# A change to a kernel

A Trainium2 kernel in raw Bass. Each change is traced through the code before it is run; then its result is given, and at the end why.

## The inputs

From the reference program:

~~~python
kernel_name = 'mk_gps_d2_gnn_r8_07d691'
~~~

The reference program's inputs, by name, type and shape:

~~~text
x: float32 [2000, 256]
src: int32 [64000]
dst: int32 [64000]
edge_attr_128: float32 [64000, 128]
edge_attr_16: float32 [64000, 16]
edge_attr_4: float32 [64000, 4]
edge_weight: float32 [64000]
L0_gnn_w1: float32 [256, 64]
L0_gnn_b1: float32 [64]
L0_gnn_kw1: float32 [128, 32]
L0_gnn_kb1: float32 [32]
L0_gnn_kw2: float32 [32, 4160]
L0_gnn_kb2: float32 [4160]
L0_gnn_w2: float32 [64, 256]
L0_gnn_b2: float32 [256]
L0_gnn_g_in: float32 [256]
L0_gnn_be_in: float32 [256]
L0_gnn_m_in: float32 [256]
L0_gnn_v_in: float32 [256]
L0_gnn_g_msg: float32 [64]
L0_gnn_be_msg: float32 [64]
L0_gnn_m_msg: float32 [64]
L0_gnn_v_msg: float32 [64]
L0_gnn_g_upd: float32 [64]
L0_gnn_be_upd: float32 [64]
L0_gnn_m_upd: float32 [64]
L0_gnn_v_upd: float32 [64]
L0_gnn_g_out: float32 [256]
L0_gnn_be_out: float32 [256]
L0_gnn_m_out: float32 [256]
L0_gnn_v_out: float32 [256]
L0_mix_w_qkv: float32 [256, 768]
L0_mix_b_qkv: float32 [768]
L0_mix_kln_g: float32 [32]
L0_mix_kln_b: float32 [32]
L0_mix_vln_g: float32 [32]
L0_mix_vln_b: float32 [32]
L0_mix_w1: float32 [256, 256]
L0_mix_b1: float32 [256]
L0_mix_w2: float32 [256, 256]
L0_mix_b2: float32 [256]
L0_ffn_weight: float32 [256, 256]
L0_ffn_bias: float32 [256]
L1_gnn_W_up0: float32 [64, 64]
L1_gnn_W_up1: float32 [64, 64]
L1_gnn_M1: float32 [16, 64]
L1_gnn_M2: float32 [64, 64]
L1_gnn_M3: float32 [64, 64]
L1_gnn_M4: float32 [64, 256]
L1_gnn_W_lin0: float32 [64, 64]
L1_gnn_W_lin1: float32 [64, 64]
L1_gnn_Wsc0: float32 [64, 64]
L1_gnn_Wsc1: float32 [64, 64]
L1_gnn_Wc0: float32 [64, 5]
L1_gnn_Wc1: float32 [64, 4]
L1_gnn_WB0: float32 [64, 64]
L1_gnn_WB1: float32 [64, 64]
L1_gnn_gamma0: float32 [64]
L1_gnn_beta0: float32 [64]
L1_gnn_gamma1: float32 [64]
L1_mix_Wqkv: float32 [1536, 256]
L1_mix_Wout: float32 [256, 512]
L1_mix_bout: float32 [256]
L1_ffn_attention_mask: float32 [8, 1, 1, 512]
L1_ffn_wr: float32 [256, 1]
L1_ffn_br: float32 [1]
L1_ffn_w1: float32 [256, 1024]
L1_ffn_b1: float32 [1024]
L1_ffn_w2: float32 [1024, 256]
L1_ffn_b2: float32 [256]
~~~

## The kernel

This version passes the check below. Parts that the changes do not touch are left out, as marked.

~~~python
from contextlib import ExitStack
import concourse.bass as bass
from concourse import mybir
F32 = mybir.dt.float32
I32 = mybir.dt.int32
F32R = mybir.dt.float32r
BF16 = mybir.dt.bfloat16
ALU = mybir.AluOpType
ACT = mybir.ActivationFunctionType
AX = mybir.AxisListType
P = 128
N, D, E = 2000, 256, 64000
NT = (N + P - 1) // P
NPAD = NT * P
LAST = N - (NT - 1) * P
ET = E // P
WIN = 8
NW = N + WIN
H = 64
# ... lines 20 to 23 left out
NB = QT // QB
XT_ = QT + 2
CH = H + 1 + KH
# ... lines 27 to 31 left out
ETP = 512
# ... lines 33 to 40 stand in the diff
OCT = 8 * P
NSLOT = 3
NCH = 500
EPS = 1e-5
SMALL = 1720
NA = 2
ARENA = 32256
RING = 7744
SEL = N // 2 - 1
RSQ0 = 1597463040
class Area:
    def __init__(self, tensor, start, end):
        self.tensor, self.at, self.end = tensor, start, end
    def take(self, n):
        a = self.at
        self.at += n
        assert self.at <= self.end, (self.at, self.end)
        return self.tensor[:, a:a + n]
def build(nc, A, out):
    ctx = ExitStack()
    with ctx:
        def sb(name, cols, dt=F32, parts=P):
# ... lines 63 to 65 left out
        arena = sb("arena", ARENA)
        ring = sb("ring", RING)
        XT = sb("XT", 2 * NPAD)[:, :].rearrange("p (k n) -> p k n", k=2)
        src = sb("src", ET, I32)
# ... lines 70 to 80 left out
        ps = ctx.enter_context(nc.psum_tensor("ps", [P, 8, 512], F32))
        sm = Area(small, 0, SMALL)
        ident = sm.take(P)
# ... lines 84 to 104 left out
        boc = sm.take(2)
        bvec = sm.take(2)
        l1v = sm.take(6).rearrange("p (v c) -> p v c", v=3)
        mvo = sm.take(4).rearrange("p (k s) -> p k s", k=2)
        sto = sm.take(2 * 4 * 6).rearrange("p (k c s) -> p k c s", k=2, c=4)
        ss = sm.take(2)
        nrm = sm.take(2)
        osc = sm.take(2)
        obi = sm.take(2)
        brc = sm.take(1)
        fb1 = sm.take(8)
# ... lines 116 to 122 stand in the diff
        def cols(off, k=2):
            return arena[:, off:off + k * NPAD].rearrange("p (k n) -> p k n", k=k)
        YT = cols(0)
        ROW = rows(4096)
        YROW = rows(8192)
# ... lines 128 to 130 left out
        MT = arena[0:H, 16384:16384 + NPAD]
# ... lines 132 to 150 left out
        AFT = r0.take(2 * 160).rearrange("p (b e) -> p b e", b=2)
# ... lines 152 to 167 left out
        wkv1 = a2.take(2048).rearrange("p (k c) -> p k c", k=2)
        GM1 = a2.take(512).rearrange("p (g c) -> p g c", g=2)
# ... lines 170 to 180 left out
        K1 = [ring[:, 6720:7232], arena[:, 29824:30336]]
        VN1 = ring[:, 7232:7744]
# ... lines 183 to 189 stand in the diff
        SS = a3.take(3 * 8 * 32).rearrange("p (o s k w) -> p o s k w", o=3, s=8, k=4)
        OH = a3.take(8 * WIN).rearrange("p (s w) -> p s w", s=8)
# ... lines 192 to 194 left out
        R3 = a3b.take(OCT // 2)
# ... lines 196 to 216 stand in the diff
        fw2 = r4.take(2048).rearrange("p (m c) -> p m c", m=8)
        OUTR = XT.rearrange("p k n -> p (k n)").rearrange("p (t d) -> p t d", d=D)
        junk = XT[:, 0, 0:N]
        mtab = nc.dram_tensor("mtab", [NPAD, H], F32, kind="Internal").ap()
        utab = nc.dram_tensor("utab", [NPAD, D], F32, kind="Internal").ap()
        lod = nc.dram_tensor("lod", [ET], F32, kind="Internal").ap()
        S = {n: sem(n) for n in (
            "s_zero", "s_idx", "s_bnl", "s_const", "s_x0", "s_x1", "s_x2", "s_w0", "s_lod", "s_lo", "s_npass", "s_dve", "s_span",
            "s_bnvar", "s_bnstd", "s_bn", "s_lt", "s_msg", "s_mt", "s_mtr", "s_mrow", "s_mtab",
            "s_wc", "s_kv", "s_kvc", "s_mx", "s_vstd", "s_kvt", "s_kvm", "s_A", "s_Am",
            "s_G", "s_Gm", "s_bv", "s_bvm", "s_h1", "s_h1e", "s_mm", "s_moe", "s_mo",
            "s_e", "s_relu", "s_tr", "s_rc", "s_mask", "s_seg", "s_oc", "s_aff", "s_ae", "s_con", "s_conc",
# ... lines 229 to 237 left out
        rowT, row, lnvar, lnstd, lny, colT, col, xtd = lnr
# ... lines 239 to 241 left out
        g1l = [sem(f"g1l{k}") for k in range(NSLOT)]
        block = ctx.enter_context(nc.Block())
        NLOAD = {}
        def fills(n, of, slots):
            return len(range(n % slots, of, slots))
# ... lines 247 to 255 left out
        def _(sp):
# ... lines 257 to 272 left out
            ld(mask32, A["mask32"], "s_const")
# ... lines 274 to 280 stand in the diff
                           (w2m.rearrange("p k c -> p (k c)"), "w2m"), (W2S.rearrange("p q j -> p (q j)"), "W2S"),
# ... lines 282 to 288 left out
            sp.dma_start(LO[:, :], lod.rearrange("(a n) -> a n", a=1).broadcast_to([P, ET])).then_inc(S["s_lo"], 16)
            sp.wait_ge(S["s_mrow"], 2)
            sp.dma_start(mtab.rearrange("(t p) h -> p t h", p=P), MROW).then_inc(S["s_mtab"], 16)
            npass = vload(sp)
            sp.wait_ge(colT[0], 8)
            with sp.Fori(0, npass) as j:
# ... lines 295 to 297 left out
                for k in range(3):
                    sp.wait_ge(eal[k], (j + 1) * fills(k, QT, 3) * 16)
                    sp.sem_inc(S["s_step"], 1)
            sp.wait_ge(S["s_ue"], 4)
            for d_, n_ in ((wkv1.rearrange("p k c -> p (k c)"), "wkv1"), (wq1.rearrange("p k c -> p (k c)"), "wq1"),
                           (woT.rearrange("p k c -> p (k c)"), "woT"), (bu.rearrange("p k c -> p (k c)"), "bu"),
                           (m1, "m1"), (m2, "m2"), (m3, "m3"), (m4, "m4"), (mask64, "mask64")):
# ... lines 305 to 311 stand in the diff
            sp.dma_start(shv.rearrange("p t k -> p (t k)"), A["sh"]).then_inc(S["s_utab"], 16)
# ... lines 313 to 317 left out
            with sp.Fori(0, npass) as j:
                sp.wait_ge(S["s_mlp"], j * MLPS + 9)
                sp.sem_inc(S["s_step"], 1)
                with sp.Fori(0, RBS) as i:
                    for k in range(3):
                        sp.wait_ge(S["s_mlp"], j * MLPS + 9 * i + 3 * k + 1)
                        for h in range(2):
                            sp.dma_start(RBF[h * H:h * H + 16, k, :],
                                         A["rbf"][bass.ds((3 * i + k) * 32 + 16 * h, 16), :]).then_inc(rbl[k], 16)
# ... lines 327 to 337 left out
        def _(pool):
# ... lines 339 to 349 left out
            with pool.Fori(0, npass) as j:
                for n in range(NQ):
# ... lines 352 to 363 stand in the diff
                if v:
                    for i in range(NT // 2):
                        act.wait_ge(rowT[v], i + 1)
                        act.activation(ROW[:, 2 * i:2 * i + 2, :].rearrange("p t d -> p (t d)"),
                                       ps[:, 4 + i % 4, :], ACT.Copy).then_inc(row[v], 1)
                act.wait_ge(lnvar[v], 1)
                act.activation(std, var, ACT.Sqrt).then_inc(lnstd[v], 1)
            def cols_out(v):
                for i in range(NT // 2):
                    c, k = divmod(i, 2)
                    act.wait_ge(colT[v], i + 1)
                    act.activation(YT[:, k, 512 * c:512 * c + 512], ps[:, i % 4, :], ACT.Copy).then_inc(col[v], 1)
# ... lines 376 to 477 left out
            for i in range(NT // 2):
                act.wait_ge(S["s_up"], i + 1)
                act.activation(UPR[:, 2 * i:2 * i + 2, :].rearrange("p t d -> p (t d)"), ps[:, 4 + i % 4, :],
                               ACT.Copy).then_inc(S["s_upr"], 1)
# ... lines 482 to 485 left out
            def collect(j, n, par):
                act.wait_ge(S["s_seg1"], j * NQ + n + 3)
                act.wait_ge(S["s_turn"], j * (NQ + 1) + n + 1)
                act.activation(EV[:, par, :], ps[:, 4, 0:D], ACT.Copy).then_inc(S["s_ev"], 1)
            def squares(u):
                for h in range(8):
                    q = act.activation(SQ1[:, 64 * h:64 * h + 64], ps[:, 6, 64 * h:64 * h + 64], ACT.Square,
# ... lines 493 to 522 stand in the diff
            act.sem_inc(S["s_ev"], 2)
            act.sem_inc(S["s_v1n"], 1)
            with act.Fori(0, npass) as j:
                for at, layer_ in enumerate((0, 1, 2, 0, 1, 0)):
                    silu(j, at, layer_)
                for o in range(NO):
                    silu(j, 3 * o + 6, 2)
# ... lines 530 to 571 stand in the diff
            def to_rows(v):
# ... lines 573 to 581 stand in the diff
                                              XT[:, k, (2 * i + t) * P:(2 * i + t + 1) * P], ident)
                    tr.then_inc(rowT[v], 1)
            def to_cols(v):
                for i in range(NT // 2):
                    c, k = divmod(i, 2)
                    pe.wait_ge(lny[v], 4 * c + 4)
                    if i >= 4:
                        pe.wait_ge(col[v], i - 3)
                    for t in range(4):
                        tr = pe.transpose(ps[:, i % 4, t * P:(t + 1) * P], YROW[:, 4 * c + t, k * P:(k + 1) * P], ident)
                    tr.then_inc(colT[v], 1)
            pe.wait_ge(S["s_const"], 16 * NLOAD["s_const"])
# ... lines 594 to 809 left out
            def weights(j, n, quad, octet):
                pe.wait_ge(S["s_prod"], j * NQ + n + 3)
                if octet is not None:
                    pe.wait_ge(S["s_silu"], j * MLPS + (3 * octet + 4 if octet else 3))
                for a in range(2):
                    c = (2 * quad + a) * P
                    for h in range(2):
                        hs = slice(h * H, (h + 1) * H)
                        mm = pe.matmul(ps[:, 2 + h, a * D:(a + 1) * D], R3[hs, c:c + P], m4[hs, :], start=True, stop=True)
                mm.then_inc(S["s_tpw"], 1)
            def segment(j, n, par, slot):
                pe.wait_ge(S["s_prod"], j * NQ + n + 4)
                pe.wait_ge(S["s_ev"], j * NQ + n + 2)
                q = Q[:, par, :, :].rearrange("p t (b c) -> p t b c", c=H)
                for k in range(4):
                    for t in range(4):
                        o = ps[32 * t:32 * t + WIN, 4, 0:D].rearrange("p (b c) -> p b c", c=H)
                        x = q[:, t, 0:4, :]
                        if k:
                            o, x = o[:, 0:k + 1:k, :], q[:, t, k + 3:8:4 - k, :]
                        mm = pe.matmul(o, SS[:, slot // 2, slot % 2 * 4 + t, k, :], x, start=(k == 0), stop=(k == 3),
                                       skip_group_check=True)
                mm.then_inc(S["s_seg1"], 1)
            def turn(j, n, par):
                pe.wait_ge(S["s_ev"], j * NQ + n + 3)
                pe.wait_ge(S["s_rmw1"], j * 4 * (NQ + 2) + 4 * (n + 2) + 1)
                for h in range(NA):
# ... lines 837 to 854 stand in the diff
                        mm = pe.matmul(ps[:, 7, g * P:(g + 1) * P], VN1[0:r, g * P:(g + 1) * P],
# ... lines 856 to 874 stand in the diff
                weights(j, 0, 0, 0)
                for o in range(NO):
                    n = 2 * o
                    weights(j, n + 1, 1, None)
                    layer(j, 3 * o + 6, o + 1, 2)
# ... lines 880 to 969 stand in the diff
        def _(dve):
            links = [0]
            def link(ins):
                links[0] += 1
                ins.then_inc(S["s_dve"], 1)
                dve.wait_ge(S["s_dve"], links[0])
            def layer_norm(v):
                for t in range(NT):
                    if v:
                        dve.wait_ge(row[v], t // 2 + 1)
                    elif t in (0, 4, 8):
                        dve.wait_ge(S[f"s_x{t // 4}"], 16 * NLOAD[f"s_x{t // 4}"])
# ... lines 982 to 1145 left out
            for i in range(8):
# ... lines 1147 to 1150 left out
                ins.then_inc(S["s_ff"], 1)
            dve.wait_ge(S["s_ff"], 8)
            dve.sem_inc(xtd[2], 1)
            layer_norm(2)
            dve.wait_ge(S["s_w1"], 16 * NLOAD["s_w1"])
# ... lines 1156 to 1160 left out
            dve.memset(acc1[:, 0:1, :], 0.0).then_inc(S["s_acc1"], 1)
            dve.wait_ge(S["s_acc1"], 2)
            link(dve.tensor_copy(base[:, :], LO[:, :]))
            dve.wait_ge(S["s_utab"], UT)
# ... lines 1165 to 1171 stand in the diff
                dve.memset(EV[:, 1, :], 0.0)
                windows(b0 + j * per + 1)
# ... lines 1174 to 1184 left out
                def add1(n, t, first):
                    if t == 0:
                        dve.wait_ge(S["s_turn"], j * (NQ + 1) + n + 3)
                    a = acc1[:, :, bass.ds(first[t], WIN)]
                    dve.wait_ge(S["s_rmw1"], j * 4 * (NQ + 2) + 4 * (n + 2) + t + 1)
                    dve.tensor_tensor(a, a, sums(t), ALU.add).then_inc(S["s_rmw1"], 1)
                def products(par, slot, part):
                    tp = ps[:, 2:4, :].rearrange("p h (a b c) -> p (h a) b c", a=2, b=4)
# ... lines 1193 to 1197 left out
                    return dve.tensor_tensor(q[:, :, 3 * part - 2:3 * part + 1, :],
                                             tp[:, :, part + 1:part + 2, :].broadcast_to([P, 4, 3, H]), x[:, :, 1:4, :],
                                             ALU.mult)
# ... lines 1201 to 1210 stand in the diff
                        dve.wait_ge(S["s_v1s"], c + 1)
                        dve.tensor_tensor(xk, xk, VS1[:, 1, :], ALU.mult).then_inc(S["s_vnf"], 1)
                        dve.wait_ge(S["s_vnf"], 12 * c + 1)
                        dve.tensor_scalar(yk.bitcast(I32), xk.bitcast(I32), 1, None,
                                          ALU.arith_shift_right).then_inc(S["s_vnf"], 1)
# ... lines 1216 to 1238 stand in the diff
                    for t in range(4):
# ... lines 1240 to 1246 left out
                        add1(n, t, first)
# ... lines 1248 to 1294 stand in the diff
            link(ins)
# ... lines 1296 to 1302 stand in the diff
            link(dve.reciprocal(osc, nrm))
# ... lines 1304 to 1330 stand in the diff
                if t:
                    link(dve.tensor_scalar(junk[:, 0:t * P], WB[:, 0:t * P], w, 0.0, ALU.is_ge, ALU.add,
                                           accum_out=cnt3[:, 0, t:t + 1]))
                link(dve.tensor_scalar(junk[:, t * P:N], WB[:, t * P:N], w, 0.0, ALU.is_gt, ALU.add,
                                       accum_out=cnt3[:, 1, t:t + 1]))
                link(dve.scalar_tensor_tensor(junk[:, 0:P], WB[:, t * P:(t + 1) * P], w, ltm, ALU.is_equal, ALU.mult,
                                              accum_out=cnt3[:, 2, t:t + 1]))
# ... lines 1338 to 1340 left out
            link(dve.tensor_tensor(mw, mw, wcol, ALU.mult))
# ... lines 1342 to 1348 stand in the diff
    import numpy as np
    import concourse.bacc as _bacc
    from concourse.bass_utils import run_bass_kernel_spmd as _run
    I = {k: np.asarray(v) for k, v in inputs.items()}
    perm = np.concatenate([np.arange(64)] + [64 + 3 * np.arange(64) + x for x in range(3)])
# ... lines 1354 to 1356 left out
    def colv(v):
        return np.ascontiguousarray(v.reshape(-1, 128).T)
    def twice(v):
        return np.concatenate([v, v])
    def blocks(parts):
        a = np.zeros((128, 2, 128), np.float32)
        for n, b in enumerate(parts):
            r = 64 * (n % 2)
            a[r:r + 64, n // 2, r:r + 64] = b
        return a.reshape(128, 256)
    A = {}
# ... lines 1368 to 1386 left out
    pat = np.zeros((2, 128, 2, 128), np.float32)
# ... lines 1388 to 1424 left out
    A["b2c"] = colv(m("b2")[perm])
    A["wfT"] = kt(np.ascontiguousarray(I["L0_ffn_weight"].T[perm][:, perm]))
# ... lines 1427 to 1433 stand in the diff
        a[:w.shape[0], :64] = w
        a[64:64 + w.shape[0], :64] = w
        return a
# ... lines 1437 to 1443 stand in the diff
    A["l1v"] = np.concatenate([colv(gam), colv(bet), colv(is0)], 1)
    Wqkv = I["L1_mix_Wqkv"][:, perm]
    A["wq1"] = kt(Wqkv[0:512])
    A["wkv1"] = kt(np.ascontiguousarray(Wqkv[512:].T))
# ... lines 1448 to 1454 stand in the diff
    A["fw2"] = kt(np.ascontiguousarray(f("w2")[:, perm]))
    A["fb2"] = np.tile(f("b2")[perm], (128, 1))
# ... lines 1457 to 1469 left out
~~~

## The check

Each version is built for the chip and then run in the instruction-level simulator with its race detector on. The run must end, and the outputs must be finite and agree with the reference within bounds. A version can fail by a data race, a semaphore race, a deadlock, NaN or inf, wrong values, a read of memory that it has not written, or a refusal by the build. The simulator fills memory that was never written with NaN and refuses most reads of bytes that still belong to an earlier tile.

## Change 1, to the kernel above

~~~diff
--- before.py
+++ after.py
@@ -33,8 +33,10 @@
 ROUND = 24
 ROUNDS = -(-ET // ROUND)
 QR = ROUND // 4
-NQ = ROUNDS * QR
-NO = NQ // 2
+NQ = ET // 4
+NO = -(-NQ // 2)
+MT1 = 5
+Y1AT = [MT1 * NT + 12 + 4 * i for i in range(8)]
 MLPS = 3 * NO + 6
 RBS = ROUNDS + 1
 UT = 80
@@ -116,7 +118,6 @@
         wcol = sm.take(NT)
         cnt3 = sm.take(3 * NT).rearrange("p (c t) -> p c t", c=3)
         mw = sm.take(NT)
-        wr = sm.take(2)
         wmean = sm.take(32)
         def rows(off):
             return arena[:, off:off + NT * D].rearrange("p (t d) -> p t d", d=D)
@@ -183,7 +184,7 @@
         AM1 = ring[:, 6720:7744].rearrange("p (g c) -> p g c", g=4)
         SQ1 = wfT.rearrange("p k c -> p (k c)")
         acc1 = arena[:, 4096:4096 + NA * NPAD].rearrange("p (h n) -> p h n", h=NA)
-        a3 = Area(arena, 4096 + NA * NPAD, 23552)
+        a3 = Area(arena, 4096 + NA * NPAD, 19456)
         G1 = a3.take(NSLOT * 4 * D).rearrange("p (g s c) -> p g s c", g=NSLOT, s=4)
         Q = a3.take(2 * 4 * 8 * H).rearrange("p (g s c) -> p g s c", g=2, s=4)
         EV = a3.take(2 * D).rearrange("p (g c) -> p g c", g=2)
@@ -196,21 +197,22 @@
         RBF = a3b.take(3 * OCT // 2).rearrange("p (g e) -> p g e", g=3)
         r3 = Area(ring, 0, 2432)
         shv = r3.take(ETP * 4).rearrange("p (t k) -> p t k", k=4)
-        AR = arena[:, 18432:22528].rearrange("p (t b c) -> p t b c", b=4, c=64)
-        BR = arena[:, 26752:30848].rearrange("p (t b c) -> p t b c", b=4, c=64)
-        TMP = [arena[:, 22528 + 512 * i:23040 + 512 * i].rearrange("p (t c) -> p t c", c=64) for i in range(4)]
-        BT = cols(12320)
-        Y1 = cols(8192)
-        OT = cols(18432)
+        SQA = arena[:, 8192:8192 + 8 * NCH].rearrange("p (q b n) -> p q b n", q=2, b=4)
+        LIN = arena[:, 23552:23552 + 4 * NCH].rearrange("p (q v n) -> p q v n", q=2, v=2)
+        VV = arena[:, 25600:25600 + 2 * NCH].rearrange("p (q n) -> p q n", q=2)
+        TP = ring[:, 6720:6720 + 2 * NCH].rearrange("p (q n) -> p q n", q=2)
+        BC = arena[:, 26752:26752 + 8 * NCH].rearrange("p (b n) -> p b n", b=4)
+        Y1 = cols(19456)
+        OT = cols(12288)
         HT = cols(12320, 8)
         WB = arena[:, 28704:28704 + NPAD]
         r4 = Area(ring, 2432, 6720)
         wl = vacc[:, 0:NA * P].rearrange("p (h c) -> p h c", h=NA)
-        bdb = r4.take(256).rearrange("p (k c) -> p k c", k=2)
+        bdb = r4.take(128).rearrange("p (v c) -> p v c", v=2)
         bds = r4.take(256).rearrange("p (k c) -> p k c", k=2)
-        wc = r4.take(9 * 64).rearrange("p (v c) -> p v c", v=9)
+        wc = r4.take(9)
         pat = r4.take(512).rearrange("p (a b c) -> p a b c", a=2, b=2)
-        wrb = r4.take(256).rearrange("p (k c) -> p k c", k=2)
+        wrr = r4.take(D)
         ltm = r4.take(P)
         fb2 = r4.take(256)
         fw1 = ring[:, 0:2048].rearrange("p (k c) -> p k c", k=2)
@@ -274,7 +276,7 @@
             ld(w1g.rearrange("p k h -> p (k h)"), A["w1g"], "s_const")
             for d_, n_ in ((kw1, "kw1"), (kb1c, "kb1c"), (idd, "idd"), (w2g, "w2g"), (wV[0:CH, :], "wV"),
                            (bq, "bq"), (b1c, "b1c"), (b2c, "b2c"), (bfc, "bfc"), (boc, "boc"),
-                           (l1v.rearrange("p v c -> p (v c)"), "l1v"), (brc, "brc"), (fb1, "fb1"), (wr, "wr"),
+                           (l1v.rearrange("p v c -> p (v c)"), "l1v"), (brc, "brc"), (fb1, "fb1"),
                            (bkvr, "bkvr"), (gkv, "gkv"), (bkv, "bkv"),
                            (wkv.rearrange("p k c -> p (k c)"), "wkv"), (wqT.rearrange("p k c -> p (k c)"), "wqT"),
                            (w1m.rearrange("p k c -> p (k c)"), "w1m"), (w1p.rearrange("p k c -> p (k c)"), "w1p"),
@@ -305,7 +307,7 @@
                 ld(d_, A[n_], "s_w1")
             sp.wait_ge(S["s_o0"], 8)
             for d_, n_ in ((wl.rearrange("p k c -> p (k c)"), "wl"), (bdb.rearrange("p k c -> p (k c)"), "bdb"),
-                           (bds.rearrange("p k c -> p (k c)"), "bds"), (wc.rearrange("p k c -> p (k c)"), "wc"),
+                           (bds.rearrange("p k c -> p (k c)"), "bds"), (wc, "wc"), (wrr, "wrr"),
                            (pat.rearrange("p a b c -> p (a b c)"), "pat"), (ltm, "ltm"), (fb2, "fb2"),
                            (fw2.rearrange("p m c -> p (m c)"), "fw2")):
                 ld(d_, A[n_], "s_w4")
@@ -352,12 +354,9 @@
                     pool.wait_ge(S["s_prod"], j * NQ + n + 1)
                     pool.sem_inc(S["s_step"], 1)
                     for k in range(4):
-                        if 4 * n + k < ET:
-                            pool.indirect_dma_start(G1[:, n % NSLOT, k, :], None, utab,
-                                                    bass.IndirectOffsetOnAxis(ap=src[:, 4 * n + k:4 * n + k + 1], axis=0)
-                                                    ).then_inc(g1l[n % NSLOT], 16)
-                        else:
-                            pool.dma_start(G1[0:1, n % NSLOT, k, 0:H], mtab[0:1, :]).then_inc(g1l[n % NSLOT], 16)
+                        pool.indirect_dma_start(G1[:, n % NSLOT, k, :], None, utab,
+                                                bass.IndirectOffsetOnAxis(ap=src[:, 4 * n + k:4 * n + k + 1], axis=0)
+                                                ).then_inc(g1l[n % NSLOT], 16)
         @block.scalar
         def _(act):
             def rows_and_std(v):
@@ -493,30 +492,30 @@
                                        accum_out=VS1[:, u, h:h + 1])
                 return q
             def mix1(j, n):
-                t, f = divmod(n, 7)
+                t, f = divmod(n, MT1)
                 c = j * NT + t
-                if t < NT and f == 1:
+                if t < NT and f == 0:
                     act.wait_ge(S["s_k1"], c + 1)
                     act.wait_ge(S["s_kvt1"], j * NT + max(t - 1, 0) + 1)
                     act.activation(K1[t % 2], ps[:, 6, :], ACT.Copy)
                     squares(0).then_inc(S["s_k1q"], 1)
-                if t < NT and f == 3:
+                if t < NT and f == 1:
                     act.wait_ge(S["s_v1"], c + 1)
                     squares(1).then_inc(S["s_v1q"], 1)
-                if t < NT and f == 6:
+                if t < NT and f == 4:
                     act.wait_ge(S["s_vnf"], 12 * c + 12)
                     act.wait_ge(S["s_kvt1"], c + 1)
                     for h in range(8):
                         v = act.activation(VN1[:, 64 * h:64 * h + 64], ps[:, 6, 64 * h:64 * h + 64], ACT.Identity,
                                            scale=RK1[:, 1, h:h + 1])
                     v.then_inc(S["s_v1n"], 1)
-                if n == 7 * NT + 5:
+                if n == MT1 * NT + 6:
                     act.wait_ge(S["s_A1"], j + 1)
                     for h in range(2):
                         v = act.activation(AM1[:, 2 * h:2 * h + 2, :].rearrange("p g c -> p (g c)"), ps[:, 6 + h, :],
                                            ACT.Copy)
                     v.then_inc(S["s_Am1"], 1)
-                if n == 7 * NT + 8:
+                if n == MT1 * NT + 9:
                     act.wait_ge(S["s_G1"], j + 1)
                     act.activation(GM1.rearrange("p g c -> p (g c)"), ps[:, 6, :], ACT.Copy).then_inc(S["s_Gm1"], 1)
             act.memzero(acc1[:, 1:NA, :]).then_inc(S["s_acc1"], 1)
@@ -530,42 +529,38 @@
                     collect(j, 2 * o, 0)
                     mix1(j, 2 * o)
                     silu(j, 3 * o + 7, 1)
-                    collect(j, 2 * o + 1, 1)
+                    if 2 * o + 1 < NQ:
+                        collect(j, 2 * o + 1, 1)
                     silu(j, 3 * o + 8, 0)
                     mix1(j, 2 * o + 1)
-            for i in range(NT // 2):
-                act.wait_ge(S["s_ar"], i + 1)
-                act.activation(AR[:, 2 * i:2 * i + 2, :, :].rearrange("p t b c -> p (t b c)"), ps[:, 4 + i % 4, :],
-                               ACT.Copy).then_inc(S["s_are"], 1)
-            def back(i):
-                c, k = divmod(i, 2)
-                act.wait_ge(S["s_bt"], i + 1)
-                act.activation(BT[:, k, 512 * c:512 * c + 512], ps[:, i % 4, :], ACT.Copy).then_inc(S["s_bte"], 1)
-            for i in range(4):
-                back(i)
-            for i in range(8):
-                c, o = divmod(i, 2)
-                act.wait_ge(S["s_y1"], i + 1)
-                act.activation(Y1[:, o, 512 * c:512 * c + 512], ps[:, 4 + i % 4, :], ACT.Identity,
-                               bias=boc[:, o:o + 1]).then_inc(S["s_y1e"], 1)
-            for i in range(4, 8):
-                back(i)
-            for i in range(8):
-                c, k = divmod(i, 2)
-                act.wait_ge(S["s_o"], i + 1)
-                act.activation(OT[:, k, 512 * c:512 * c + 512], ps[:, 4 + i % 4, :], ACT.Copy).then_inc(S["s_oe"], 1)
+            for q in range(2):
+                act.wait_ge(S["s_w4"], 16 * NLOAD["s_w4"])
+                act.wait_ge(S["s_ar"], 2 * q + 1)
+                a0 = ps[:, 4 * q, 0:NCH]
+                act.activation(SQA[:, q, 0, :], a0, ACT.Square).then_inc(S["s_are"], 1)
+                act.activation(LIN[:, q, 0, :], a0, ACT.Identity, bias=wc[:, 0:1], scale=wc[:, 1:2]).then_inc(S["s_are"], 1)
+                act.activation(LIN[:, q, 1, :], a0, ACT.Identity, bias=wc[:, 5:6], scale=wc[:, 6:7]).then_inc(S["s_are"], 1)
+                for b in range(1, 4):
+                    act.wait_ge(S["s_ar"], 2 * q + 1 + b // 2)
+                    act.activation(SQA[:, q, b, :], ps[:, 4 * q + b, 0:NCH], ACT.Square).then_inc(S["s_are"], 1)
             act.wait_ge(S["s_nvar"], 1)
             act.activation(nrm, nrm, ACT.Sqrt).then_inc(S["s_nstd"], 1)
+            act.wait_ge(S["s_nr"], 2)
+            for c in range(4):
+                h, q = divmod(c, 2)
+                for k in range(2):
+                    act.activation(OT[:, k, c * NCH:(c + 1) * NCH], ps[:, 4 * q + 2 * h + k, 0:NCH], ACT.Identity,
+                                   bias=obi[:, k:k + 1], scale=osc[:, k:k + 1]).then_inc(S["s_oe"], 1)
             rows_and_std(3)
             cols_out(3)
-            for c in range(4):
-                act.wait_ge(S["s_wb"], c + 1)
-                act.activation(WB[:, 512 * c:512 * c + 512], ps[:, 4 + c, :], ACT.Identity,
-                               bias=brc[:, 0:1]).then_inc(S["s_wbe"], 1)
             for i in range(32):
                 c, m = divmod(i, 8)
+                if i == 4:
+                    for c4 in range(4):
+                        act.wait_ge(S["s_wb"], c4 + 1)
+                        act.activation(WB[:, 512 * c4:512 * c4 + 512], ps[:, c4, :], ACT.Copy).then_inc(S["s_wbe"], 1)
                 act.wait_ge(S["s_hh"], i + 1)
-                act.activation(HT[:, m, 512 * c:512 * c + 512], ps[:, i % 4, :], ACT.Gelu_apprx_tanh,
+                act.activation(HT[:, m, 512 * c:512 * c + 512], ps[:, 4 + i % 4, :], ACT.Gelu_apprx_tanh,
                                bias=fb1[:, m:m + 1]).then_inc(S["s_he"], 1)
         @block.tensor
         def _(pe):
@@ -573,9 +568,11 @@
                 pe.wait_ge(xtd[v], 1)
                 for i in range(NT // 2):
                     if v == 3:
-                        pe.wait_ge(xtd[v], i // 2 + 1)
+                        pe.wait_ge(xtd[v], min(-(-2 * P * (i + 1) // NCH), 4))
                     if i >= 4:
                         pe.wait_ge(row[v], i - 3)
+                    elif v == 3:
+                        pe.wait_ge(S["s_oe"], 8)
                     for t in range(2):
                         for k in range(2):
                             tr = pe.transpose(ps[:, 4 + i % 4, t * D + k * P:t * D + (k + 1) * P],
@@ -837,18 +834,18 @@
                     tr = pe.transpose(turned[:, h * P:(h + 1) * P], EV[:, par, h * P:(h + 1) * P], ident)
                 tr.then_inc(S["s_turn"], 1)
             def mix1(j, n):
-                t, f = divmod(n, 7)
+                t, f = divmod(n, MT1)
                 c = j * NT + t
-                if t < NT and f in (0, 2):
+                if t < NT and f in (0, 1):
                     if f == 0:
                         pe.wait_ge(S["s_v1n"], c + 1)
                     else:
                         pe.wait_ge(S["s_k1q"], c + 1)
                     for k in range(2):
-                        mm = pe.matmul(ps[:, 6, :], YT[:, k, t * P:(t + 1) * P], wkv1[:, k, 256 * f:256 * f + 512],
+                        mm = pe.matmul(ps[:, 6, :], YT[:, k, t * P:(t + 1) * P], wkv1[:, k, 512 * f:512 * f + 512],
                                        start=(k == 0), stop=(k == 1))
                     mm.then_inc(S["s_k1" if f == 0 else "s_v1"], 1)
-                if 1 <= t <= NT and f == 1:
+                if 1 <= t <= NT and f == 2:
                     pe.wait_ge(S["s_v1n"], c + 1)
                     r = P if t < NT else LAST
                     for g in range(4):
@@ -856,19 +853,29 @@
                                        K1[(t - 1) % 2][0:r, g * P:(g + 1) * P], start=(t == 1 and g == 0), stop=(t == NT),
                                        skip_group_check=True)
                     mm.then_inc(S["s_kvt1"], 1)
-                if n == 7 * NT + 4:
+                if n == MT1 * NT + 5:
                     pe.wait_ge(S["s_kvm1"], j + 1)
                     for g in range(4):
                         mm = pe.matmul(ps[:, 6 + g // 2, (g % 2) * D:(g % 2 + 1) * D], KVM1[:, g, :], woT[:, g, :],
                                        start=True, stop=True)
                     mm.then_inc(S["s_A1"], 1)
-                if n == 7 * NT + 7:
+                if n == MT1 * NT + 8:
                     pe.wait_ge(S["s_Am1"], j + 1)
                     for c in range(2):
                         for g in range(4):
                             mm = pe.matmul(ps[:, 6, c * D:(c + 1) * D], wq1[:, g, c * P:(c + 1) * P], AM1[:, g, :],
                                            start=(g == 0), stop=(g == 3))
                     mm.then_inc(S["s_G1"], 1)
+                if n in Y1AT:
+                    i = Y1AT.index(n)
+                    c, o = divmod(i, 2)
+                    pe.wait_ge(S["s_Gm1"], j + 1)
+                    if i >= 2:
+                        pe.wait_ge(S["s_y1e"], j * 8 + i - 1)
+                    for k in range(2):
+                        mm = pe.matmul(ps[:, 6 + i % 2, :], GM1[:, k, o * P:(o + 1) * P], YT[:, k, 512 * c:512 * c + 512],
+                                       start=(k == 0), stop=(k == 1))
+                    mm.then_inc(S["s_y1"], 1)
             with pe.Fori(0, npass) as j:
                 for at, (o, layer_) in enumerate(((0, 0), (0, 1), (0, 2), (1, 0), (1, 1), (2, 0))):
                     layer(j, at, o, layer_)
@@ -880,90 +887,78 @@
                     segment(j, n, 0, 2 * (o % 3))
                     mix1(j, n)
                     turn(j, n - 1, 1)
-                    weights(j, n + 2, 0, o + 1)
+                    if n + 1 < NQ:
+                        weights(j, n + 2, 0, o + 1)
                     layer(j, 3 * o + 7, o + 2, 1)
-                    segment(j, n + 1, 1, 2 * (o % 3) + 1)
-                    mix1(j, n + 1)
+                    if n + 1 < NQ:
+                        segment(j, n + 1, 1, 2 * (o % 3) + 1)
+                        mix1(j, n + 1)
                     layer(j, 3 * o + 8, o + 3, 0)
                     turn(j, n, 0)
-                pe.wait_ge(S["s_Gm1"], j + 1)
-                turn(j, NQ - 1, 1)
+                pe.wait_ge(S["s_y1e"], (j + 1) * 8)
                 pe.wait_ge(S["s_silu"], (j + 1) * MLPS)
                 for k in range(3):
                     pe.wait_ge(rbl[k], (j + 1) * RBS * 32)
             pe.wait_ge(S["s_base1"], 1)
             pe.wait_ge(S["s_w4"], 16 * NLOAD["s_w4"])
-            for i in range(NT // 2):
-                if i >= 4:
-                    pe.wait_ge(S["s_are"], i - 3)
-                for t in range(2):
-                    for h in range(NA):
-                        mm = pe.matmul(ps[:, 4 + i % 4, t * D + h * P:t * D + (h + 1) * P],
-                                       acc1[:, h, (2 * i + t) * P:(2 * i + t + 1) * P], wl[:, h, :], start=True, stop=True)
-                mm.then_inc(S["s_ar"], 1)
-            def back(i):
-                c, k = divmod(i, 2)
-                pe.wait_ge(S["s_b"], c // 2 + 1)
-                if i >= 4:
-                    pe.wait_ge(S["s_bte"], i - 3)
-                for t in range(4):
-                    tr = pe.transpose(ps[:, i % 4, t * P:(t + 1) * P],
-                                      BR[:, 4 * c + t, 2 * k:2 * k + 2, :].rearrange("p b c -> p (b c)"), ident)
-                tr.then_inc(S["s_bt"], 1)
-            for i in range(4):
-                back(i)
-            pe.wait_ge(S["s_Gm1"], npass)
-            for i in range(8):
-                c, o = divmod(i, 2)
-                pe.wait_ge(S["s_are"], i + 5) if i < 4 else pe.wait_ge(S["s_y1e"], i - 3)
+            def half(c):
+                return slice(c * H, (c + 1) * H)
+            def span_of(h, q):
+                return slice((2 * h + q) * NCH, (2 * h + q + 1) * NCH)
+            for q in range(2):
+                for p in range(2):
+                    for h in range(2):
+                        for r in range(2):
+                            mm = pe.matmul(ps[half(h), 4 * q + 2 * p + r, 0:NCH], wl[half(r), p, half(r)],
+                                           acc1[half(r), p, span_of(h, q)], start=True, stop=True)
+                    mm.then_inc(S["s_ar"], 1)
+            for q in range(2):
+                pe.wait_ge(S["s_b"], q + 1)
                 for k in range(2):
-                    mm = pe.matmul(ps[:, 4 + i % 4, :], GM1[:, k, o * P:(o + 1) * P], YT[:, k, 512 * c:512 * c + 512],
-                                   start=(k == 0), stop=(k == 1))
-                mm.then_inc(S["s_y1"], 1)
-            for i in range(4, 8):
-                back(i)
-            for i in range(8):
-                c, k = divmod(i, 2)
-                pe.wait_ge(S["s_bte"], i + 1)
-                pe.wait_ge(S["s_oe"], i - 3) if i >= 4 else pe.wait_ge(S["s_y1e"], i + 5)
-                pe.matmul(ps[:, 4 + i % 4, :], bdb[:, k, :], BT[:, k, 512 * c:512 * c + 512], start=True, stop=False)
-                pe.matmul(ps[:, 4 + i % 4, :], bds[:, k, :], YT[:, k, 512 * c:512 * c + 512], start=False,
-                          stop=True).then_inc(S["s_o"], 1)
+                    for h in range(2):
+                        pe.matmul(ps[:, 4 * q + 2 * h + k, 0:NCH], bds[:, k, :], YT[:, k, span_of(h, q)],
+                                  start=True, stop=False, skip_group_check=True)
+                    for r in range(2):
+                        for h in range(2):
+                            mm = pe.matmul(ps[half(r), 4 * q + 2 * h + k, 0:NCH], bdb[half(h), min(2 * k + r, 1), :],
+                                           BC[half(h), 2 * k + r, q * NCH:(q + 1) * NCH], start=False, stop=True,
+                                           skip_group_check=True)
+                    mm.then_inc(S["s_o"], 1)
             pe.wait_ge(S["s_nr"], 1)
             for o in range(2):
                 for k in range(2):
-                    mm = pe.matmul(ps[:, 0, o:o + 1], pat[:, k, o, :], ss[:, k:k + 1], start=(k == 0), stop=(k == 1))
+                    mm = pe.matmul(ps[:, 0, NCH + o:NCH + o + 1], pat[:, k, o, :], ss[:, k:k + 1], start=(k == 0),
+                                   stop=(k == 1))
             mm.then_inc(S["s_nre"], 1)
             to_rows(3)
             to_cols(3)
-            pe.wait_ge(row[3], 8)
             pe.wait_ge(S["s_fw1"], 16)
-            for c in range(4):
-                pe.wait_ge(col[3], 2 * c + 2)
-                for k in range(2):
-                    mm = pe.matmul(ps[:, 4 + c, :], wrb[:, k, :], YT[:, k, 512 * c:512 * c + 512],
-                                   start=(k == 0), stop=(k == 1))
-                mm.then_inc(S["s_wb"], 1)
-            for i in range(4):
-                pe.wait_ge(S["s_wbe"], 4)
-                for t in range(4):
-                    tr = pe.transpose(ps[:, 4 + i, t * P:(t + 1) * P], WB[:, (4 * i + t) * P:(4 * i + t + 1) * P], ident)
-                tr.then_inc(S["s_wct"], 1)
             for i in range(32):
                 c, m = divmod(i, 8)
+                pe.wait_ge(col[3], 2 * c + 2)
+                if i == 0:
+                    pe.wait_ge(row[3], 8)
+                if i == 4:
+                    pe.wait_ge(col[3], 8)
+                    pe.wait_ge(S["s_wcol"], 1)
+                    for t in range(NT):
+                        tr = pe.transpose(ps[:, t // 4, t % 4 * P:(t % 4 + 1) * P],
+                                          wcol[:, t:t + 1].broadcast_to([P, P]), ident)
+                        if t % 4 == 3:
+                            tr.then_inc(S["s_wb"], 1)
                 if i >= 4:
                     pe.wait_ge(S["s_he"], i - 3)
                 for k in range(2):
-                    mm = pe.matmul(ps[:, i % 4, :], fw1[:, k, m * P:(m + 1) * P], YT[:, k, 512 * c:512 * c + 512],
+                    mm = pe.matmul(ps[:, 4 + i % 4, :], fw1[:, k, m * P:(m + 1) * P], YT[:, k, 512 * c:512 * c + 512],
                                    start=(k == 0), stop=(k == 1))
                 mm.then_inc(S["s_hh"], 1)
-            pe.wait_ge(S["s_wcol"], 4)
+            pe.wait_ge(S["s_wbe"], 4)
             for t in range(NT):
                 pe.wait_ge(S["s_he"], 8 * (t // 4) + 8)
                 if t >= 4:
                     pe.wait_ge(S["s_out"], t - 3)
                 for m in range(8):
-                    mm = pe.matmul(ps[:, 4 + t % 4, 0:D], HT[:, m, t * P:(t + 1) * P], fw2[:, m, :],
+                    mm = pe.matmul(ps[:, t % 4, 0:D], HT[:, m, t * P:(t + 1) * P], fw2[:, m, :],
                                    start=(m == 0), stop=(m == 7))
                 mm.then_inc(S["s_yy"], 1)
         @block.vector
@@ -1165,7 +1160,7 @@
             dve.sem_inc(S["s_prod"], 3)
             dve.sem_inc(S["s_rmw1"], 1)
             with dve.Fori(0, npass) as j:
-                per = 4 + 2 * NO
+                per = 3 + 2 * NO
                 b0 = npass * (2 + 2 * NB)
                 dve.memset(turned, 0.0)
                 dve.memset(ps[:, 4, 0:D], 0.0)
@@ -1201,10 +1196,10 @@
                 for step in range(2):
                     select(0, 0, 0, step)
                 def mix1(n):
-                    t, f = divmod(n, 7)
+                    t, f = divmod(n, MT1)
                     c = j * NT + t
                     xk, tk, yk = VS1[:, 0, :], RK1[:, 0, :], RK1[:, 1, :]
-                    if t < NT and f == 4:
+                    if t < NT and f == 2:
                         dve.wait_ge(S["s_v1q"], c + 1)
                         vs = VS1.rearrange("p u h -> p (u h)")
                         dve.tensor_scalar(vs, vs, 1.0 / 64, EPS, ALU.mult, ALU.add).then_inc(S["s_v1s"], 1)
@@ -1216,23 +1211,30 @@
                         dve.wait_ge(S["s_vnf"], 12 * c + 2)
                         dve.tensor_scalar(yk.bitcast(I32), yk.bitcast(I32), -1, RSQ0, ALU.mult,
                                           ALU.add).then_inc(S["s_vnf"], 1)
-                    if t < NT and f in (4, 5):
-                        for i in ((0,), (1, 2))[f - 4]:
+                    if t < NT and f in (2, 3):
+                        for i in ((0,), (1, 2))[f - 2]:
                             dve.wait_ge(S["s_vnf"], 12 * c + 3 * i + 3)
                             dve.tensor_tensor(tk, yk, yk, ALU.mult).then_inc(S["s_vnf"], 1)
                             dve.wait_ge(S["s_vnf"], 12 * c + 3 * i + 4)
                             dve.scalar_tensor_tensor(tk, tk, -0.5, xk, ALU.mult, ALU.mult).then_inc(S["s_vnf"], 1)
                             dve.wait_ge(S["s_vnf"], 12 * c + 3 * i + 5)
                             dve.scalar_tensor_tensor(yk, tk, 1.5, yk, ALU.add, ALU.mult).then_inc(S["s_vnf"], 1)
-                    if n == 7 * NT + 3:
+                    if n == MT1 * NT + 4:
                         dve.wait_ge(S["s_kvt1"], (j + 1) * NT + 1)
                         dve.tensor_tensor(KVM1, ps[:, 7, :].rearrange("p (g c) -> p g c", g=4),
                                           mask64.unsqueeze(1).broadcast_to([P, 4, P]), ALU.mult).then_inc(S["s_kvm1"], 1)
+                    if n - 1 in Y1AT:
+                        i = Y1AT.index(n - 1)
+                        c, o = divmod(i, 2)
+                        dve.wait_ge(S["s_y1"], j * 8 + i + 1)
+                        dve.scalar_tensor_tensor(Y1[:, o, 512 * c:512 * c + 512], ps[:, 6 + i % 2, :], boc[:, o:o + 1],
+                                                 XT[:, o, 512 * c:512 * c + 512], ALU.add, ALU.add
+                                                 ).then_inc(S["s_y1e"], 1)
                 for n in range(NQ):
                     first = window_starts(4 * n - 8, 4)
                     dve.wait_ge(S["s_tpw"], j * (NQ + 1) + n + 1)
                     dve.wait_ge(S["s_seg1"], j * NQ + n + 1)
-                    dve.wait_ge(g1l[n % NSLOT], (j * (NQ // NSLOT) + n // NSLOT + 1) * 64)
+                    dve.wait_ge(g1l[n % NSLOT], (j * fills(n, NQ, NSLOT) + n // NSLOT + 1) * 64)
                     for part in range(3):
                         ins = products(n % 2, n % NSLOT, part)
                     ins.then_inc(S["s_prod"], 1)
@@ -1248,47 +1250,31 @@
                 next_windows(b0 + j * per + per)
             dve.drain().then_inc(S["s_base1"], 1)
             dve.wait_ge(S["s_w4"], 16 * NLOAD["s_w4"])
-            t0, t1, t2, t3 = TMP
-            def W(v):
-                return wc[:, v, :].unsqueeze(1).broadcast_to([P, NT // 2, 64])
-            def tt(o, a, b, op):
-                link(dve.tensor_tensor(o, a, b, op))
-            for h in range(2):
-                A_ = AR[:, h * NT // 2:(h + 1) * NT // 2, :, :]
-                B_ = BR[:, h * NT // 2:(h + 1) * NT // 2, :, :]
-                A0 = A_[:, :, 0, :]
-                dve.wait_ge(S["s_are"], 4 * h + 4)
-                tt(t0, A_[:, :, 1, :], A_[:, :, 1, :], ALU.mult)
-                tt(t1, A_[:, :, 2, :], A_[:, :, 2, :], ALU.mult)
-                tt(t0, t0, t1, ALU.add)
-                tt(t1, A_[:, :, 3, :], A_[:, :, 3, :], ALU.mult)
-                tt(t0, t0, t1, ALU.add)
-                tt(t1, A0, A0, ALU.mult)
-                tt(t2, A0, W(1), ALU.mult)
-                tt(t2, t2, W(0), ALU.add)
-                tt(t3, t1, W(3), ALU.mult)
-                tt(t2, t2, t3, ALU.add)
-                tt(t3, t0, W(4), ALU.mult)
-                tt(t2, t2, t3, ALU.add)
-                tt(t2, t2, A0, ALU.mult)
-                tt(t3, t0, W(2), ALU.mult)
-                tt(B_[:, :, 0, :], t2, t3, ALU.add)
-                tt(t2, A0, W(6), ALU.mult)
-                tt(t2, t2, W(5), ALU.add)
-                tt(t3, t1, W(7), ALU.mult)
-                tt(t2, t2, t3, ALU.add)
-                tt(t3, t0, W(8), ALU.mult)
-                tt(t2, t2, t3, ALU.add)
+            for q in range(2):
+                nodes = slice(q * NCH, (q + 1) * NCH)
+                a = [ps[:, 4 * q + b, 0:NCH] for b in range(4)]
+                q0, q1, q2, q3 = [SQA[:, q, b, :] for b in range(4)]
+                u, v, vv, tp = LIN[:, q, 0, :], LIN[:, q, 1, :], VV[:, q, :], TP[:, q, :]
+                dve.wait_ge(S["s_are"], 6 * q + 3)
+                dve.scalar_tensor_tensor(u, q0, wc[:, 3:4], u, ALU.mult, ALU.add)
+                dve.scalar_tensor_tensor(v, q0, wc[:, 7:8], v, ALU.mult, ALU.add)
+                dve.wait_ge(S["s_are"], 6 * q + 5)
+                link(dve.tensor_tensor(vv, q1, q2, ALU.add))
+                dve.wait_ge(S["s_are"], 6 * q + 6)
+                link(dve.tensor_tensor(vv, vv, q3, ALU.add))
+                link(dve.scalar_tensor_tensor(v, vv, wc[:, 8:9], v, ALU.mult, ALU.add))
+                dve.scalar_tensor_tensor(u, vv, wc[:, 4:5], u, ALU.mult, ALU.add).then_inc(S["s_bt"], 1)
                 for x in range(3):
-                    ins = dve.tensor_tensor(B_[:, :, 1 + x, :], A_[:, :, 1 + x, :], t2, ALU.mult)
-                ins.then_inc(S["s_b"], 1)
-            dve.wait_ge(S["s_y1e"], 8)
-            for k in range(2):
-                link(dve.tensor_tensor(XT[:, k, :], XT[:, k, :], Y1[:, k, :], ALU.add))
-            dve.wait_ge(S["s_oe"], 8)
-            for k in range(2):
-                for c in range(4):
-                    ins = dve.bn_stats(sto[:, k, c, :], OT[:, k, c * NCH:(c + 1) * NCH])
+                    dve.tensor_tensor(BC[:, 1 + x, nodes], a[1 + x], v, ALU.mult)
+                dve.wait_ge(S["s_bt"], 2 * q + 1)
+                dve.tensor_tensor(tp, a[0], u, ALU.mult).then_inc(S["s_bt"], 1)
+                dve.wait_ge(S["s_bt"], 2 * q + 2)
+                dve.scalar_tensor_tensor(BC[:, 0, nodes], vv, wc[:, 2:3], tp, ALU.mult, ALU.add).then_inc(S["s_b"], 1)
+            for q in range(2):
+                for k in range(2):
+                    dve.wait_ge(S["s_o"], 2 * q + k + 1)
+                    for h in range(2):
+                        ins = dve.bn_stats(sto[:, k, 2 * h + q, :], ps[:, 4 * q + 2 * h + k, 0:NCH])
             link(ins)
             for k in range(2):
                 ins = dve.bn_aggr(mvo[:, k, :], sto[:, k, :, :].rearrange("p c s -> p (c s)"))
@@ -1296,7 +1282,7 @@
             link(dve.tensor_tensor(ss, mvo[:, :, 0], mvo[:, :, 0], ALU.mult))
             dve.tensor_tensor(ss, ss, mvo[:, :, 1], ALU.add).then_inc(S["s_nr"], 1)
             dve.wait_ge(S["s_nre"], 1)
-            link(dve.tensor_copy(nrm, ps[:, 0, 0:2]))
+            link(dve.tensor_copy(nrm, ps[:, 0, NCH:NCH + 2]))
             link(dve.tensor_copy(nrm[0:H, 0:1], mvo[0:H, 0, 1:2]))
             dve.tensor_scalar(nrm, nrm, EPS, None, ALU.add).then_inc(S["s_nvar"], 1)
             dve.wait_ge(S["s_nstd"], 1)
@@ -1304,27 +1290,21 @@
             link(dve.tensor_tensor(osc, osc, l1v[:, 0, :], ALU.mult))
             link(dve.tensor_tensor(obi, mvo[:, :, 0], osc, ALU.mult))
             link(dve.tensor_tensor(obi, obi, l1v[:, 2, :], ALU.mult))
-            link(dve.tensor_tensor(obi, l1v[:, 1, :], obi, ALU.subtract))
-            dve.tensor_copy(wrb, wr.unsqueeze(2).broadcast_to([P, 2, P]))
+            dve.tensor_tensor(obi, l1v[:, 1, :], obi, ALU.subtract).then_inc(S["s_nr"], 1)
             for c in range(4):
+                dve.wait_ge(S["s_oe"], 2 * c + 2)
                 for k in range(2):
-                    xc = XT[:, k, 512 * c:512 * c + 512]
-                    ins = dve.scalar_tensor_tensor(xc, OT[:, k, 512 * c:512 * c + 512], osc[:, k:k + 1], xc, ALU.mult,
-                                                   ALU.add)
-                links[0] += 1
-                ins.then_inc(S["s_dve"], 1)
-            for c in range(4):
-                dve.wait_ge(S["s_dve"], links[0] - 3 + c)
-                for k in range(2):
-                    xc = XT[:, k, 512 * c:512 * c + 512]
-                    ins = dve.tensor_scalar(xc, xc, obi[:, k:k + 1], None, ALU.add)
+                    nodes = slice(c * NCH, (c + 1) * NCH)
+                    ins = dve.tensor_tensor(XT[:, k, nodes], Y1[:, k, nodes], OT[:, k, nodes], ALU.add)
                 ins.then_inc(xtd[3], 1)
             layer_norm(3)
-            for i in range(4):
-                dve.wait_ge(S["s_wct"], i + 1)
-                dve.tensor_copy(wcol[:, 4 * i:4 * i + 4],
-                                ps[:, 4 + i, :].rearrange("p (t c) -> p t c", c=P)[:, :, 0]).then_inc(S["s_wcol"], 1)
-            dve.wait_ge(S["s_wcol"], 4)
+            for t in range(NT):
+                dve.wait_ge(lny[3], t + 1)
+                ins = dve.scalar_tensor_tensor(OUTR[:, t, :], YROW[:, t, :], 1.0, wrr, ALU.mult,
+                                               ALU.mult, accum_out=wcol[:, t:t + 1])
+            link(ins)
+            dve.tensor_scalar(wcol, wcol, brc[:, 0:1], None, ALU.add).then_inc(S["s_wcol"], 1)
+            dve.wait_ge(S["s_wbe"], 4)
             link(dve.memset(cnt3[:, 0, 0:1], 0.0))
             for t in range(NT):
                 w = wcol[:, t:t + 1]
@@ -1342,7 +1322,7 @@
             for t in range(NT):
                 dve.wait_ge(S["s_yy"], t + 1)
                 o = OUTR[:, t, :]
-                link(dve.tensor_tensor(o, ps[:, 4 + t % 4, 0:D], fb2, ALU.add))
+                link(dve.tensor_tensor(o, ps[:, t % 4, 0:D], fb2, ALU.add))
                 link(dve.scalar_tensor_tensor(o, o, mw[:, t:t + 1], ROW[:, t, :], ALU.mult, ALU.add))
                 dve.tensor_tensor(o, o, YROW[:, t, :], ALU.add).then_inc(S["s_out"], 1)
 def kernel(**inputs):
@@ -1427,7 +1407,7 @@
     A["bfc"] = colv(I["L0_ffn_bias"][perm])
     g1 = lambda n: I["L1_gnn_" + n]
     A["bu"] = blocks([g1("W_up0")] + [g1("W_up1")] * 3)
-    A["bdb"] = blocks([g1("WB0")] + [g1("WB1")] * 3)
+    A["bdb"] = np.tile(np.concatenate([g1("WB0"), g1("WB1")], 1), (2, 1))
     A["bds"] = blocks([g1("Wsc0")] + [g1("Wsc1")] * 3)
     def two(w):
         a = np.zeros((128, 128), np.float32)
@@ -1437,7 +1417,7 @@
     A["m1"], A["m2"], A["m3"] = two(g1("M1")), two(g1("M2")), two(g1("M3"))
     A["m4"] = np.tile(g1("M4"), (2, 1))
     A["wl"] = blocks([g1("W_lin0")] + [g1("W_lin1")] * 3)
-    A["wc"] = np.tile(np.concatenate([g1("Wc0").T.reshape(-1), g1("Wc1").T.reshape(-1)]), (128, 1))
+    A["wc"] = np.tile(np.concatenate([g1("Wc0"), g1("Wc1")], 1), (2, 1))
     gam = np.concatenate([g1("gamma0")] + [g1("gamma1")] * 3)
     bet = np.concatenate([g1("beta0"), np.zeros(192, np.float32)])
     is0 = np.concatenate([np.ones(64, np.float32), np.zeros(192, np.float32)])
@@ -1448,7 +1428,7 @@
     A["woT"] = kt(np.ascontiguousarray(I["L1_mix_Wout"][perm].T))
     A["boc"] = colv(I["L1_mix_bout"][perm])
     f = lambda n: I["L1_ffn_" + n]
-    A["wr"] = colv(f("wr")[perm, 0])
+    A["wrr"] = np.tile(f("wr")[perm, 0], (128, 1))
     A["brc"] = np.tile(f("br"), (128, 1))
     A["fw1"] = kt(f("w1")[perm])
     A["fb1"] = colv(f("b1"))
~~~

### Trace

1. Hunks in order.
- Constants: `NQ` 126 to 125, `NO` stays 63; `MT1 = 5`, `Y1AT` = 92, 96, ..., 120.
- Layout: `wr` dropped; `a3` end 23552 to 19456; new `SQA`, `LIN`, `VV`, `TP`, `BC`; `Y1` and `OT` moved; `bdb`, `wc` resized; `wrr` in place of `wrb`.
- SP loads: `wr` out, `wc` flat, `wrr` in. Pool: padding branch gone.
- ACT: `mix1` phases, odd `collect` guarded, node-wise tail over banks 0-7, `OT`, `WB`, `HT` banks.
- PE: `to_rows(3)` waits, `mix1`, Y1 matmuls in banks 6/7, guarded odd quad, new tail.
- DVE: `per`, `mix1`, Y1 evacuation, gather wait, tail algebra, `wcol`. Host: `bdb`, `wc`, `wrr`.

2. Quad counts. ET = 500, so `4*n+k` peaks at 499 and `src` stays in bounds. `weights` runs 1 + 63 + 62 = 126 = NQ+1 times. The last, `weights(j, 125, ...)`, needs s_prod 128 = 3 + 125; product 124 needs s_tpw 125, already given by `weights(124)`. `turn` runs for -1..124, that is 126 = NQ+1, so the removed closing turn is accounted for. `collect` gives 125 plus the initial 2, and `turn(124)` waits for 127. `per` was NQ+4 = 130 and is now NQ+4 = 129. Layers reach octet 65, and RBS = 22 supplies 66.

3. Gather slots. `fills` is 42, 42, 41. At n = 124, slot 1 waits for 42*64, which its 42 fills reach. Does slot reuse hold across passes? Within a pass, s_prod >= n+1 means product n-3 is done. In a second pass, n = 0 waits for 126, products 0..122, while product 123 also reads slot 0, since 125 % 3 = 2. That is a hole if `npass` exceeds 1. `npass` is loaded from data. With 64000 edges on 2000 nodes, a column of 128 dst-sorted edges would cover about 4 nodes against WIN = 8, so one pass is the likely value. The lines that decide it are left out. This risk stays open.

4. Does the odd parity hurt Q across passes? The DVE tail's adds must see turn 124, which follows collect 124 and segment 124. The exact tail is left out, but s_rmw1 counts 4*(NQ+2) per pass and agrees.

5. mix1, t = 0: PE n=0 writes K to bank 6; ACT n=0 copies and squares (s_k1q). PE n=1 writes V after s_k1q, columns 512:1024 of 1024. ACT n=1 squares, DVE n=2,3 give 12 s_vnf increments, ACT n=4 writes VN1, PE n=5 waits s_v1n 2. KV for tile 0 runs at n=7. ACT n=9 waits s_kvt1 before rewriting VN1. Last: KV n=82, DVE mask 84, A 85, AM 86, G 88, GM 89. AM1 overlays K1[0] and VN1, but s_A1 comes after the KV matmuls, which complete in order. No waiting cycle appears in PE's order segment, mix1, turn.

6. Y1. i=0 at n=92 waits s_Gm1; ACT's bank 7 read into AM1 is before that. i=2 waits s_y1e 1, i=7 waits 6. DVE consumes at 93..121, all below 125. One input is PSUM and one SBUF, which VectorE may take. XT was added over full width before, so its pad columns are defined. The pass ends on s_y1e 8, which frees banks 6/7.

7. Space. Y1 is 19456:23552. a3 starts at 8192; visible takes are 3072+4096+512+768+64 = 8512, up to 16704, leaving 2752 columns. The assertion bounds a3 itself. r4 holds 128+256+9+512+256+128+256+2048 = 3593 of 4288. The hidden a2 and a3b origins cannot be summed.

8. Are banks 0-7 free for the first tail matmuls? PE waits s_silu, s_y1e and s_base1, covering ACT's silu, DVE's Y1 reads, products and turned. Output bank 4q+2p+r always takes row tile r, so no bank sees two different row tiles; the halves h use separate quadrants, and `start=True` clears only written quadrants (the Trainium skill, PSUM page).

9. ACT and DVE both read these banks. DVE touches `a[...]` only after s_are 6q+6, the end of ACT's six reads for q. Values 3 and 5 cover exactly the SBUF operands used. s_bt goes 1,2 then 3,4; every dependent DVE step has a link or an s_bt wait. u = w0+w1·A0+w3·A0²+w4·|v|², v likewise with 5..8, and BC0 = vv·w2 + A0·u: the old polynomial. The old transposed reshape implies [64,5] and [64,4], so concatenation gives 9 columns.

10. Second matmuls: PE waits s_b q+1, after all DVE reads. The full-width `bds` matmul sets the bits over all quadrants, then each half adds. Component 2k+r lands at half r. Its row tile overlaps the full matmul's rows, and completion is in order.

11. `pat` writes bank 0 columns 500:502 with start. Does that spoil columns 0:500? Only bits are cleared, data stays (the same page), and s_nr 1 follows all bn_stats. ACT then reads after s_nr 2. Layout (2h+q)*500 matches `span_of` and `sto`.

12. XT waits: i=1 needs ceil(512/500)=2, i=3 needs 3, i=7 capped at 4. Pad columns keep old finite values. Banks 4-7 and, through program order, 0-3 are freed by s_oe 8. OT pads are never read.

13. wcol: the product goes to OUTR, overlaying XT, after layer_norm waited for all rows, so PE's transposes are finished. A link orders the bias add. The broadcast transpose puts wcol[j] in column j exactly, so `is_equal` still matches. Banks 0-3 are guarded by col[3] 8, then s_wbe 4 before `yy`. HH uses 4-7 after row[3] 8. HT overlays OT, Y1, LIN and BC only after their readers are upstream of LN. ACT takes HH 0..3, then s_wb; PE issues them in that order, so neither side blocks the other.

14. Weighing: no certain fault is found. The riskiest new accesses are the shared tail banks, closed by `dve.wait_ge(S["s_are"], 6 * q + 6)`, and Y1 at 19456, bounded by the a3 limit. What remains is slot reuse if more than one pass runs, which would show as a data race, and left-out area origins. The forecast is a pass.

Verdict before the run: it passes the check (chance of passing: 77 in 100).

### Result

The version passed the check. It also gave the right result on a Trainium2 chip.

## Why change 1 passed

A near version failed with a data race:

~~~text
RaceCondition: Single-core race (core 0)
WRITE(XT) without proper synchronization with prior op WRITE(XT) which is DVE instruction #2332, but this WRITE is only synchronized with DVE instructions through #2320.
Prior Instruction I-38034 : DVE TensorScalarPtr wait:S[lny3]>=1 out=[dt.float32@XT_set:[[4096, 128], [1, 256]], dt.float32@small_set+1120:[[1720, 128], [1, 1]]] in=[dt.float32@arena_set+8192:[[32256, 128], [1, 256]], 1, dt.float32@ring_set+3337:[[7744, 128], [1, 256]]] op0=AluOpType.mult reverse0=False op1=AluOpType.mult reverse1=False apply_transpose=False is_tensor_scalar_addr=False is_scalar_tensor_tensor=True is_tensor_tensor_scan=False negate_second_output=False 
[cut]
~~~

From that version to this one (the hunks that bear on the fault; 5 others are left out):

~~~diff
--- before.py
+++ after.py
@@ -1299,5 +1301,5 @@
             for t in range(NT):
                 dve.wait_ge(lny[3], t + 1)
-                ins = dve.scalar_tensor_tensor(junk[:, t * D % 1024:t * D % 1024 + D], YROW[:, t, :], 1.0, wrr, ALU.mult,
+                ins = dve.scalar_tensor_tensor(OUTR[:, t, :], YROW[:, t, :], 1.0, wrr, ALU.mult,
                                                ALU.mult, accum_out=wcol[:, t:t + 1])
             link(ins)
~~~

The easiest place to break was the `wcol` loop on VectorE. It issues sixteen `scalar_tensor_tensor` instructions with only one `link(ins)` after the loop. The `lny[3]` waits order the reads of `YROW` but do not wait for earlier products of this loop.

It holds because each product has its own destination. `OUTR[:, t, :]` gives columns 256t to 256t+255 of `XT`, so the sixteen tiles fill 4096 columns once, and `accum_out` takes a separate `wcol` column each time. `link(ins)` then precedes the bias add and the later `junk` writes.

The near version wrote `junk[:, t * D % 1024:t * D % 1024 + D]`, which repeats every four tiles. The message's prior write waits `S[lny3]>=1`, reads `arena_set+8192` and writes `XT` from offset 0, so it is t = 0. The later write is cut off; likely it is t = 4, whose start is 4 * 256 % 1024 = 0. Nothing awaited orders the two: the message says the later write is synchronized only through DVE #2320, while the prior one is #2332.

The deciding rule behind the message: overlapping writes by two VectorE instructions need a wait or an explicit drain between them. The code supplies disjoint addresses instead. What the near version does on a chip is not run.

The trace in hindsight. The forecast was right. Step 13 came nearest: it covers PE's earlier reads of `XT` and the link before the bias add, but never asks whether the sixteen products overlap one another, which is where the near version failed. Step 14 instead names the shared tail banks as the riskiest access. Steps 4 and 7 rested on left-out lines; the pass settles their counts and area origins for this run. Step 3's doubt, product 123 still reading slot 0 when a second pass refills it, is settled only for the `npass` that ran; its one-pass value was a guess, and a larger `npass` is not run.

To carry over. When a loop of VectorE instructions writes throwaway outputs with one semaphore wait after the loop, compute each destination range and check whether a modulo or reused scratch makes two of them overlap without a wait between.
